# A change to a kernel

A Trainium2 kernel in raw Bass for eight cores. Each change is traced through the code before it is run; then its result is given, and at the end why.

## The inputs

The reference program's inputs, by name, type and shape, before any split over the cores:

~~~text
x: float32 [8, 224, 512]
ctx_1024: float32 [8, 750, 512]
L0_attn_Wq: float32 [512, 512]
L0_attn_Wkv_short: float32 [512, 1024]
L0_attn_Wkv_long: float32 [512, 1024]
L0_attn_Wo: float32 [512, 512]
L0_attn_mix_weight: float32 []
L0_attn_decay_factor: float32 []
L0_xattn_Wq: float32 [512, 512]
L0_xattn_Wkv: float32 [1024, 512]
L0_xattn_Wo: float32 [512, 512]
L0_ffn_router_w: float32 [512, 4]
L0_ffn_router_b: float32 [4]
L0_ffn_wq: float32 [4, 512, 512]
L0_ffn_bq: float32 [4, 512]
L0_ffn_wk: float32 [4, 512, 512]
L0_ffn_bk: float32 [4, 512]
L0_ffn_wv: float32 [4, 512, 512]
L0_ffn_bv: float32 [4, 512]
L0_ffn_wo: float32 [4, 512, 512]
L0_ffn_bo: float32 [4, 512]
~~~

## The kernel

This version passes the check below. Parts that the changes do not touch are left out, as marked.

~~~python
from contextlib import ExitStack
import concourse.bass as bass
from concourse import mybir
ALU = mybir.AluOpType
ACT = mybir.ActivationFunctionType
AX = mybir.AxisListType
F32 = mybir.dt.float32
F32R = mybir.dt.float32r
CORES, L, D, H, E, C = 8, 224, 512, 16, 4, 750
HD = D // H
T = L // 2
QT = L // T
KC = D // 128
M = KC
R = 128 // HD
# ... lines 16 to 22 left out
NST = 2
NPV = 2
SPLIT_ROWS = 3 * HD
DMA = 16
class BankRing:
    def __init__(self, tiles, order, new_sem, name):
        self.tiles, self.at = tiles, {job: i for i, job in enumerate(order)}
# ... lines 30 to 43 left out
class Chain:
    def __init__(self, eng, sem):
        self.eng, self.sem, self.k = eng, sem, 0
    def add(self, ins):
# ... lines 48 to 65 left out
class Stage:
    def __init__(self, name, new_sem, passes, key_tiles, key_size, scale, slots, score_jobs, max_row, rows):
        self.passes, self.kt, self.ks, self.scale, self.slots = passes, key_tiles, key_size, scale, slots
        self.score_jobs, self.max_row, self.rows = score_jobs, max_row, rows
        self.tiles = passes * R * key_tiles
        self.pv_uses = 1 + passes * R
        def s(what):
            return new_sem(f"{name}_{what}")
        self.loaded = s("loaded")
        self.normed = s("normed")
        self.high_ready = s("high_ready")
        self.stack_ready = [s(f"stack_ready{r}") for r in range(R)]
        self.score_ready = s("score_ready")
        self.score_read = s("score_read")
        self.max_turned = s("max_turned")
        self.max_in_stack = s("max_in_stack")
        self.st_ready = s("st_ready")
        self.exp_done = s("exp_done")
        self.p_used = s("p_used")
        self.pv_free = s("pv_free")
        self.dve_chain = s("dve_chain")
        self.o_ready = s("o_ready")
# ... lines 88 to 91 left out
    for job in jobs:
# ... lines 93 to 97 left out
        for j, job in enumerate(jobs):
# ... lines 99 to 111 left out
        mm = pe.matmul(o, a, b, start=(i == 0), stop=(i == len(products) - 1))
    return mm
def pe_channels(pe, ring, job, j, w, xnt, tiles=range(2), half_way=None):
    for c in tiles:
# ... lines 116 to 118 left out
        mm = pe_products(pe, ring.bank(job)[:, c * L:(c + 1) * L],
                         [([part[:, k, m * 128:(m + 1) * 128] for part in w], [part[:, k, :] for part in xnt])
                          for k in range(KC)], half_way if c == 0 else None)
        if c == 1:
            mm.then_inc(ring.ready, 1)
def pe_values(pe, ring, job, t, w, src, size):
    take_bank(pe, ring, job)
    pe_products(pe, ring.bank(job)[0:size, :],
                [([part[:, k, t * size:(t + 1) * size] for part in src], [part[:, k, :] for part in w])
                 for k in range(KC)]).then_inc(ring.ready, 1)
# ... lines 129 to 131 left out
def pe_take_scores(pe, g, n, k):
    if k == 0:
        pe.wait_ge(g.exp_done, n * g.tiles + NST)
    elif k >= NST:
        pe.wait_ge(g.score_read, n * g.score_jobs + (k - NST + 1))
def pe_scores(pe, g, st, n, p, r, j, q_stack, k_stack, rows, decay):
    job = (p * R + r) * (M // 2) + j
    pe_take_scores(pe, g, n, job)
    for a in range(2):
        for q in range(QT):
            o = st[job % NST][0:T, a, q * L:(q + 1) * L]
            mm = pe.matmul(o, q_stack[0:rows, r, 2 * j + a, q * T:(q + 1) * T], k_stack[0:rows, r, 2 * j + a, :],
# ... lines 144 to 147 left out
def pe_turn_maxima(pe, g, n, pv, neg_max, ident):
    pe.wait_ge(g.score_read, (n + 1) * g.score_jobs)
    pe.wait_ge(g.pv_free, n * g.pv_uses + 1)
    for p in range(g.passes):
        for q in range(QT):
            mm = pe.transpose(pv[0][0:H, p * L + q * T:p * L + (q + 1) * T], neg_max[:, p, q, :], ident[0:T, 0:T])
    mm.then_inc(g.max_turned, 1)
def pe_value_products(pe, g, bank, r, t, ones, v, p, with_sums=True):
    for sums in range(1 + with_sums):
        for m in range(M):
            head = R * m + r
            left = ones[0:g.ks, :] if sums else v[0:g.ks, t, head * HD:(head + 1) * HD]
# ... lines 160 to 166 stand in the diff
        if i >= NST:
            fill(i - NST)
        pe.wait_ge(g.exp_done, n * g.tiles + (i + 1))
        if i < g.tiles:
            p, r, t = tiles[i]
            for m in range(M):
                o = st[i % NST][0:g.ks, m // 2, (m % 2) * L:(m % 2 + 1) * L]
                mm = pe.matmul(o, k_stacks[p][0:g.rows[p], r, m, t * g.ks:(t + 1) * g.ks],
                               q_stack[0:g.rows[p], r, m, :], start=True, stop=not decays[p])
# ... lines 176 to 187 stand in the diff
    for r in range(R):
        group_done(q, r)
        mm = pe.matmul(ring.bank(job)[0:T, 0:D // 2], o[:, r, q * T:(q + 1) * T], w[:, r, columns(h)],
                       start=(r == 0), stop=(r == R - 1))
# ... lines 192 to 204 left out
    return slice(h * (D // 2), (h + 1) * (D // 2))
def halves_of_rows():
    return [slice(q, q + 1) for q in range(QT)]
def act_transposed(act, ring, job, j, xnt):
# ... lines 209 to 220 stand in the diff
        c.normalised += 1
        dve.bn_aggr(c.mean_var[:, q, :], c.stats[:, q, 0:groups, :].rearrange("p g s -> p (g s)")
                    ).then_inc(c.root_in, 1)
    veps, root, inv, rstd, step = (t[:, rows] for t in (c.veps, c.root, c.inv, c.rstd, c.step))
    dve.wait_ge(c.root_in, c.normalised)
    chain.add(dve.tensor_scalar(veps, c.mean_var[:, rows, 1], EPS, None, ALU.add))
    dve.wait_ge(c.root_out, c.normalised)
    chain.link(dve.reciprocal(inv, root))
    for q in range(rows.start, rows.stop):
        chain.add(dve.scalar_tensor_tensor(out=c.step[:, q:q + 1], in0=c.inv[:, q:q + 1], scalar=c.veps[:, q:q + 1],
                                           in1=c.inv[:, q:q + 1], op0=ALU.mult, op1=ALU.mult))
    chain.wait()
    chain.link(dve.tensor_scalar(step, step, -0.5, 1.5, ALU.mult, ALU.add))
# ... lines 234 to 238 left out
def dve_maxima(dve, g, st, n, p, r, j, neg_max):
    job = (p * R + r) * (M // 2) + j
    dve.wait_ge(g.score_ready, n * g.score_jobs + (job + 1))
    dve.tensor_reduce(neg_max[:, p, :, M * r + 2 * j:M * r + 2 * j + 2], st[job % NST][0:T, :, 0:2 * L]
                      .rearrange("p a (q n) -> p q a n", q=QT), AX.X, ALU.max, negate=True
                      ).then_inc(g.score_read, 1)
def dve_max_rows(dve, g, n, pv, max_row):
    dve.wait_ge(g.max_turned, n + 1)
    dve.tensor_copy(max_row[:, 0:g.passes, :].rearrange("h p n -> h (p n)"), pv[0][0:H, 0:g.passes * L]
                    ).then_inc(g.pv_free, 1)
def dve_residual(dve, normed, chain, ring, stage, c):
    for q, rows in enumerate(halves_of_rows()):
        for h in range(2):
            job, part = f"{stage}.out{2 * q + h}", c.x_sb[:, q, columns(h)]
            wait_done(dve, ring, job)
            dve.tensor_tensor(part, part, ring.bank(job)[0:T, 0:D // 2], ALU.add).then_inc(ring.freed(job), 1)
            wait_read(dve, ring, job)
            chain.add(dve.bn_stats(c.stats[:, q, h, :], part))
# ... lines 257 to 263 stand in the diff
            group = p * R + r
# ... lines 265 to 270 stand in the diff
                                     in1=bank[:, 0:L], op0=ALU.mult, op1=ALU.mult).then_inc(g.pv_free, 1)
            dve.wait_ge(g.pv_free, 3 + group)
            if p:
                o_chain.link(dve.tensor_tensor(o, o, weighted[:], ALU.add))
def dve_norm_split(dve, g, n, chain, o_chain, pv, recip, weighted, o_split, ahead_of):
    for r in range(R):
        bank = pv[r % NPV]
        ahead_of(r)
        dve.wait_ge(g.p_used, n * g.tiles + ((r + 1) * g.kt + g.slots))
        spans = [slice(0, L)] if r < R - 1 else [slice(q * T, (q + 1) * T) for q in range(QT)]
        for span in spans:
            high, low = o_split[:, 0, r, span], o_split[:, 1, r, span]
            chain.link(dve.reciprocal(recip[:, span], bank[:, L:2 * L][:, span]))
            dve.tensor_tensor(high, recip[:, span], bank[:, span], ALU.mult)
            product = dve.tensor_tensor(weighted[:, span], recip[:, span], bank[:, span], ALU.mult)
# ... lines 286 to 290 left out
            o_chain.link(dve.tensor_tensor(low, weighted[:, span], high.bitcast(F32), ALU.subtract))
def load_max_rows(eng, g, n, q_stack, max_row):
    eng.wait_ge(g.pv_free, n * g.pv_uses + 2)
    for p in range(g.passes):
        row = g.max_row + p
        eng.dma_start(q_stack[row:row + 1, :, :, :].rearrange("o r m n -> o (r m) n").bitcast(F32),
                      max_row[:, p, :].bitcast(F32)).then_inc(g.max_in_stack, DMA)
def load_stack(eng, ready, r, stack, high, low, high_blocks, low_block):
    src = slice(HD * r, HD * (r + 1))
    for block in high_blocks:
        eng.dma_start(stack[HD * block:HD * (block + 1), r, :, :].bitcast(F32), high[src, :, :].bitcast(F32)
                      ).then_inc(ready, DMA)
    eng.dma_start(stack[HD * low_block:HD * (low_block + 1), r, :, :].bitcast(F32), low[src, :, :].bitcast(F32)
# ... lines 304 to 315 left out
class Common:
    def __init__(self, nc, ctx):
        def sb(name, shape, dt=F32):
            return ctx.enter_context(nc.sbuf_tensor(name, shape, dt))
        self.bank_pair = ctx.enter_context(nc.psum_tensor("bank", [128, NA, 512], F32))
        self.bank = [self.bank_pair[:, i, :] for i in range(NA)]
        self.st_all = ctx.enter_context(nc.psum_tensor("st", [128, 2 * NST, 512], F32))
        self.st = [self.st_all[:, 2 * i:2 * i + 2, :] for i in range(NST)]
        self.pv = [ctx.enter_context(nc.psum_tensor(f"pv{i}", [128, 512], F32)) for i in range(NPV)]
# ... lines 325 to 338 left out
        self.router_w, self.router_bias = sb("router_w", [128, KC, E]), sb("router_bias", [T, E])
# ... lines 340 to 342 left out
        self.new_sem = lambda name: ctx.enter_context(nc.semaphore(name))
# ... lines 344 to 346 left out
        self.ones = sb("ones", [128, HD])
# ... lines 348 to 350 left out
        with ExitStack() as raw_scope:
            self.w = raw_scope.enter_context(nc.sbuf_tensor("w", [128, 5, KC, D], F32))
        self.w_split = sb("w_split", [128, 5, KC, D], F32R)
        self.raw_loaded = [ctx.enter_context(nc.semaphore(f"raw_loaded{i}")) for i in range(RAWS)]
        with ExitStack() as first_scope:
            self.w_first = [first_scope.enter_context(nc.sbuf_tensor(f"w_first_{half}", [128, KC, D], F32R))
                            for half in ("high", "low")]
def attentions(nc, c, x_in, a_weights, mix, decay, dist_in, ident_in, ctx_in, x_weights, cos_in, sin_in, rot_in,
               e_weights, router_w, router_b, value_bias):
    with ExitStack() as ctx:
        def sb(name, shape, dt=F32, scope=ctx):
            return scope.enter_context(nc.sbuf_tensor(name, shape, dt))
        new_sem = c.new_sem
        def outs(stage):
            return [f"{stage}.out{i}" for i in range(2 * QT)]
        names_a = ("q", "ks", "kl")
        split_a = [f"a.{name}{j}" for name in names_a for j in range(2)]
        values_a = [f"a.{name}{q}" for name in ("vs", "vl") for q in range(QT)]
        along_scores = ["x.k0", "x.k1", "x.rk0", "x.k2", "x.rk1", "x.k3", "x.rk2", "x.k4"]
        at_turn = ["x.rk3", "x.k5"]
        along_tiles = {0: ["x.rk4", "x.k6"], 2: ["x.rk5", "x.k7"], 4: ["x.rk6"], 6: ["x.rk7"]}
# ... lines 372 to 374 left out
        order = (["a.xnt0", "a.xnt1"] + split_a + values_a + along_scores + at_turn
                 + [job for jobs in along_tiles.values() for job in jobs] + at_join + outs("a") + at_norm
                 + ["x.xnt0", "x.xnt1"] + queries_x + ["x.rq0", "x.rq1"] + at_stack
                 + along_x + ["x.max0"] + outs("x"))
        turned = [job for job in order if job[:3] in ("x.r",) or job[2] == "r"]
# ... lines 380 to 386 stand in the diff
        x_loaded = [new_sem(f"a_x_loaded{q}") for q in range(QT)]
        knobs_loaded, dist_loaded = new_sem("a_knobs_loaded"), new_sem("a_dist_loaded")
        a_w_loaded = {name: new_sem(f"a_w_loaded_{name}") for name in ("q", "ks", "vs", "kl", "vl", "out")}
        x_w_loaded = {name: new_sem(f"x_w_loaded_{name}") for name in ("q", "k", "v", "out")}
        ctx_loaded = new_sem("x_ctx_loaded")
# ... lines 392 to 403 left out
        summed = new_sem("x_summed")
# ... lines 405 to 410 left out
        with ExitStack() as raw_scope:
            ctx_raw = sb("x_ctx", [128, KC, C], F32, raw_scope)
        ctx_low = sb("x_ctx_low", [128, KC, C], F32R)
        with ExitStack() as bias_scope:
            dist, distances = sb("a_dist", [T, QT, L], F32, bias_scope), sb("a_distances", [T, QT, L], F32R, bias_scope)
        q_raw, diagonal, rot = sb("x_q_raw", [128, M, L]), sb("a_diagonal", [T, T], F32R), sb("x_rot", [128, 128])
        q_stack = sb("q_stack", [128, R, M, L], F32R)
        o_sb = sb("o", [128, R, L])
        xnt_rot = sb("xnt_rot", [128, KC * L])
        xnt = xnt_rot[:].rearrange("p (k n) -> p k n", k=KC)
        sin_part = xnt_rot[:].rearrange("p (s n) -> p s n", s=2)
        recip, weighted = sb("recip", [128, L]), sb("weighted", [128, L])
# ... lines 423 to 425 left out
        knobs, alpha = sb("a_knobs", [128, 2]), sb("a_alpha", [128, 2])
        slope, slope_high, is_flat = sb("a_slope", [128, 1]), sb("a_slope_high", [128, 1], F32R), sb("a_is_flat", [128, 1])
        key_scale, exp_scale = sb("a_key_scale", [128, 1]), sb("a_exp_scale", [128, 1])
        with ExitStack() as early_scope:
            w_halves = [[sb(f"a_w_{half}{i}", [128, KC, D], F32R, early_scope) for half in ("high", "low")]
# ... lines 431 to 437 stand in the diff
            high = {name: sb(f"a_{name}_high", [128, M, L], F32R, self_scope) for name in names_a}
            low = {name: sb(f"a_{name}_low", [128, M, L], F32R, self_scope) for name in names_a}
            k_stacks = [sb(f"a_k_stack{p}", [128, R, M, L], F32R, self_scope) for p in range(2)]
            vs = [sb(f"a_v{p}", [T, QT, D], F32, self_scope) for p in range(2)]
        ctx_high = sb("x_ctx_high", [128, KC, C], F32R)
        v = sb("x_v", [CK, CKT, D])
        q_high = sb("x_q_high", [128, M, L], F32R)
        k_stack = sb("x_k_stack", [128, R, M, C], F32R)
        a_w = {name: w[:, i, :, :] for i, name in enumerate(("q", "ks", "kl", "out"))} | {
            name: w_values[name][:] for name in w_values}
        x_w = {name: w[:, i, :, :] for name, i in (("k", 4), ("q", 0), ("v", 1), ("out", 2))}
        x_high, x_low = ({name: c.w_split[:, i, :, :] for name, i in places}
                         for places in ((("k", 2), ("v", 4)), (("k", 4), ("v", 1))))
        split_weights = ["ks", "kl", "vs", "vl"]
        a_w_parts = {name: w_halves[i % 2] for i, name in enumerate(split_weights)}
        split_behind = {None: "ks", "a.q1": "kl", "a.ks1": "vs", "a.kl1": "vl"}
        decays = [(diagonal, distances), None]
# ... lines 455 to 458 left out
        p_x, pair_space = spaces[:x.slots], spaces[x.slots:x.slots + 2]
        x_pairs = x.tiles // 2 - 1
        def rotated(job):
            j = int(job[-1])
            if job[3] == "q":
                part = slice(2 * j, 2 * j + 2)
                cos_j, sin_j = (t[:, 0:L].unsqueeze(1).broadcast_to([128, 2, L]) for t in (cos, sin))
                return q_raw[:, part, :], q_high[:, part, :], cos_j, sin_j, 2 * L
# ... lines 467 to 472 left out
        def steps_of(job):
            return [(job, k) for k in range(1 if job[2] == "r" else KC)]
        def spread(jobs, places):
            steps = [step for job in jobs for step in steps_of(job)]
            return [steps[i * len(steps) // places:(i + 1) * len(steps) // places] for i in range(places)]
        beside_a = spread(along_scores, jobs_a)
# ... lines 479 to 483 left out
        for i in range(R * group_tiles):
            x_order.append(("tile", i))
            left = jobs_x - first_mixed
            jobs = [("job", first_mixed + k) for k in range(i * left // mixed_tiles, (i + 1) * left // mixed_tiles)
# ... lines 488 to 490 left out
            issued = first_mixed + min(i + 1, mixed_tiles) * left // mixed_tiles
# ... lines 492 to 496 left out
        spare = NST
        def job_slot(k):
            return k % NST if k < first_mixed else (spare if (k - first_mixed) % 2 else NST - 1)
# ... lines 500 to 507 left out
        def _(sp):
# ... lines 509 to 531 left out
            for r in range(R):
                load_stack(sp, a.stack_ready[r], r, q_stack, high["q"], low["q"], *Q_BLOCKS)
                load_stack(sp, a.stack_ready[r], r, k_stacks[0], high["ks"], low["ks"], *K_BLOCKS)
            sp.wait_ge(long_ready[R - 1], DMA * long_loads)
            load(a_w["out"], a_weights["out"], a_w_loaded["out"])
            load_max_rows(sp, a, 0, q_stack, max_row)
# ... lines 538 to 543 left out
            sp.wait_ge(a.p_used, a.tiles + a.slots)
# ... lines 545 to 547 left out
            sp.wait_ge(low_ready, len(context_keys))
# ... lines 549 to 551 left out
            for r in range(R):
                load_stack(sp, x.stack_ready[r], r, q_stack, q_high, q_raw, *Q_BLOCKS)
            for r in range(R):
# ... lines 555 to 558 left out
                sp.dma_start(q_stack[x.max_row:x.max_row + 1, r, :, :].bitcast(F32),
# ... lines 560 to 564 left out
        def _(pool):
            pool.memset(c.eps[:], EPS).then_inc(c.eps_set, 1)
            pool.memset(c.nothing[:], 0.0).then_inc(c.nothing_set, 1)
            pool.memset(c.ones[:], 1.0).then_inc(constants_set, 1)
            pool.memset(one_row[:], 1.0).then_inc(constants_set, 1)
            pool.wait_ge(constants_set, 2)
            pool.memset(k_stacks[1][SPLIT_ROWS:SPLIT_ROWS + 1, :, :, :].bitcast(F32), 0.0
# ... lines 572 to 574 left out
            for r in range(R):
                load_stack(pool, long_ready[r], r, k_stacks[1], high["kl"], low["kl"], *K_BLOCKS)
# ... lines 577 to 580 left out
                pool.tensor_tensor(raw, raw, cos_j, ALU.mult).then_inc(cos_ready, 1)
            def split_sum(job):
                raw, high_part, _, _, _ = rotated(job)
                done = turned.index(job) + 1
                pool.wait_ge(summed, done)
# ... lines 586 to 597 stand in the diff
            for job in turned_queries:
                cosines(job)
            for k in range(x_pairs):
                pool.wait_ge(x.exp_done, 2 * (2 * k + 2))
                if k >= len(pair_space):
                    pool.wait_ge(pair_summed, k - len(pair_space) + 1)
                pool.tensor_tensor(pair_space[k % len(pair_space)][0:CK], p_x[2 * k % x.slots][0:CK],
                                   p_x[(2 * k + 1) % x.slots][0:CK], ALU.add).then_inc(pair_added, 1)
        @block.scalar
        def _(act):
            act.sem_inc(a.exp_done, NST)
            def evacuate(job):
# ... lines 610 to 615 left out
                if stage == "a" and what in names_a:
                    if what == "ks":
                        act.wait_ge(bias_ready, 1)
                    act.activation(high[what][:, 2 * j:2 * j + 2, :].rearrange("p c n -> p (c n)"),
                                   bank[:, 0:2 * L], ACT.Identity,
                                   scale=key_scale[:, 0:1] if what == "ks" else 1.0).then_inc(a.high_ready, 1)
                    return
                if stage == "a":
                    to, source = vs[what == "vl"][:, j, :], bank[0:T, :]
                elif what == "v":
                    to, source = v[:, j, :], bank[0:CK, :]
                elif what == "q":
                    to, source = q_raw[:, 2 * j:2 * j + 2, :].rearrange("p c n -> p (c n)"), bank[:, 0:2 * L]
# ... lines 629 to 646 left out
            def round_context(tiles):
                for k in tiles:
                    act.copy(ctx_high[:, k, :], ctx_raw[:, k, :]).then_inc(ctx_rounded, 1)
            for job in split_a:
                evacuate(job)
                round_behind(job)
                if job == "a.kl0":
                    act.wait_ge(x_w_loaded["k"], DMA)
                    act.wait_ge(a_w_split, split_weights.index("kl") + 1)
# ... lines 656 to 666 left out
            act.activation(alpha[:, 0:1], knobs[:, 0:1], ACT.Exp, scale=-1.0).then_inc(mix_in, 1)
            evacuate_all(along_scores + at_turn)
            def behind_exps(i):
                evacuate_all(along_tiles.get(i - NST, ()))
                k, rest = divmod(i - 7, 2)
# ... lines 672 to 679 stand in the diff
            evacuate_all(at_norm)
            act.wait_ge(summed, len(context_keys))
            evacuate_all(["x.xnt0", "x.xnt1"] + queries_x)
            for job in turned_queries:
                raw, high_part, _, _, _ = rotated(job)
                act.wait_ge(summed, turned.index(job) + 1)
# ... lines 686 to 689 left out
            for i in range(x.tiles):
                act.wait_ge(x.p_used, i + 1)
                if 0 <= (i - x.slots) // 2 < x_pairs:
                    act.wait_ge(pair_added, (i - x.slots) // 2 + 1)
                p_banks, st_banks = (p_x[i % x.slots][0:CK].rearrange("p (a b) n -> p a (b n)", a=2),
                                     c.st[tile_slot(i)][0:CK, :, 0:2 * L])
                if i < mixed_tiles:
                    for h in range(2):
                        act.wait_ge(x.st_ready, 2 * i + h + 1)
                        act.activation(p_banks[:, h, :], st_banks[:, h, :], ACT.Exp, scale=x.scale
                                       ).then_inc(x.exp_done, 1)
                else:
                    act.wait_ge(x.st_ready, 2 * (i + 1))
                    act.activation(p_banks, st_banks, ACT.Exp, scale=x.scale).then_inc(x.exp_done, 2)
                if i in first_weight_at:
                    k = first_weight_at.index(i)
# ... lines 706 to 709 left out
        def _(dve):
            chain = Chain(dve, a.dve_chain)
            dve.sem_inc(a.pv_free, 1)
            def sin_half(job):
                j = turned.index(job)
                _, _, _, sin_j, size = rotated(job)
                wait_done(dve, ring, job)
                if j >= 2:
                    dve.wait_ge(summed, j - 1)
                dve.tensor_tensor(blocks(sin_part[:, j % 2, 0:size], job), blocks(ring.bank(job)[:, 0:size], job),
                                  sin_j, ALU.mult).then_inc(ring.freed(job), 1)
            def rotate(job):
                j = turned.index(job)
# ... lines 723 to 725 left out
                dve.tensor_tensor(raw, raw, blocks(sin_part[:, j % 2, 0:size], job), ALU.add).then_inc(summed, 1)
# ... lines 727 to 731 left out
            for q in range(QT):
                dve.wait_ge(x_loaded[q], DMA)
                chain.add(dve.bn_stats(c.stats[:, q, 0, :], c.x_sb[:, q, :]))
# ... lines 735 to 737 left out
            def prepare_bias():
# ... lines 739 to 747 left out
                chain.link(dve.tensor_copy(key_scale[:], exp_scale[:]))
                chain.link(dve.reciprocal(exp_scale[:], key_scale[:]))
                dve.tensor_scalar(exp_scale[:], exp_scale[:], a.scale, None, ALU.mult).then_inc(bias_ready, 1)
# ... lines 751 to 755 left out
            def split_behind_job(job):
                if job in split_behind:
                    name = split_behind[job]
                    high_part, low_part = a_w_parts[name]
                    dve.wait_ge(a_w_rounded, split_weights.index(name) + 1)
# ... lines 761 to 766 left out
            for i, job in enumerate(split_a):
                name, part = job[2:-1], slice(2 * int(job[-1]), 2 * int(job[-1]) + 2)
                dve.wait_ge(a.high_ready, i + 1)
                dve.scalar_tensor_tensor(
                    out=low[name][:, part, :].rearrange("p c n -> p (c n)"), in0=ring.bank(job)[:, 0:2 * L],
                    scalar=key_scale[:, 0:1] if name == "ks" else 1.0,
# ... lines 773 to 781 left out
            for k in range(KC):
# ... lines 783 to 785 left out
            fed = [[job for job, _ in steps if job in turned] for steps in beside_a]
            for i in range(jobs_a):
                dve_maxima(dve, a, c.st, 0, i // (R * M // 2), i // (M // 2) % R, i % (M // 2), c.neg_max)
# ... lines 789 to 792 left out
            dve_max_rows(dve, a, 0, c.pv, max_row)
            dve.wait_ge(mix_in, 1)
            chain.link(dve.tensor_scalar(alpha[:, 0:1], alpha[:, 0:1], 1.0, None, ALU.add))
            chain.link(dve.reciprocal(alpha[:, 0:1], alpha[:, 0:1]))
            chain.link(dve.tensor_scalar(alpha[:, 1:2], alpha[:, 0:1], -1.0, 1.0, ALU.mult, ALU.add))
            for job in fed[-2]:
                rotate(job)
            rotate_all(fed[-1] + at_turn)
            def rotations(group):
# ... lines 802 to 808 stand in the diff
            for job in turned_queries:
                rotate(job)
            for i, job in enumerate(turned_queries):
                raw, high_part, _, _, _ = rotated(job)
                dve.wait_ge(q_high_ready, i + 1)
                dve.tensor_tensor(raw, raw, high_part.bitcast(F32), ALU.subtract).then_inc(q_low_ready, 1)
            def invert(group, span):
                if group < R - 1:
                    dve.wait_ge(pair_summed, (group + 1) * group_tiles // 2)
                else:
                    dve.wait_ge(x.p_used, x.tiles + x.slots)
                if group:
                    dve.wait_ge(x.pv_free, group)
                dve.reciprocal(recip[:, span], c.pv[group % NPV][:, L:2 * L][:, span]).then_inc(x.o_ready, 1)
            def divide(group):
                dve.wait_ge(x.o_ready, len(halves) * (group + 1))
                dve.tensor_tensor(o_sb[:, group, :], recip[:], c.pv[group % NPV][:, 0:L], ALU.mult
# ... lines 826 to 852 left out
            for q, half in enumerate(halves):
                invert(R - 1, half)
                dve.wait_ge(x.o_ready, len(halves) * (R - 1) + (q + 1))
                dve.tensor_tensor(o_sb[:, R - 1, half], recip[:, half], c.pv[(R - 1) % NPV][:, half], ALU.mult
# ... lines 857 to 859 left out
        def _(pe):
            pe.sem_inc(a.p_used, a.slots)
            pe.sem_inc(x.p_used, x.slots)
# ... lines 863 to 868 left out
            def step(job, k):
                j, bank = int(job[-1]), ring.bank(job)
                if k == 0:
                    if job == "x.k0":
                        pe.wait_ge(ctx_split, KC)
                        pe.wait_ge(x_w_split["k"], 1)
                    if job == "x.v0":
                        pe.wait_ge(x_w_split["v"], KC)
# ... lines 877 to 889 left out
                elif job[2] == "k":
                    m, part = j // 2, slice((j % 2) * HALF, (j % 2 + 1) * HALF)
                    m, part = j // 2, slice((j % 2) * (C - CHUNK), (j % 2) * (C - CHUNK) + CHUNK)
                    last = k == KC - 1
# ... lines 894 to 896 left out
                else:
                    last = k == KC - 1
# ... lines 899 to 903 left out
            def steps(jobs):
                for job in jobs:
                    for _, k in steps_of(job):
                        step(job, k)
            def idle(bank, products):
                pe_keep_busy(pe, c, bank, products)
            def tokens(g, stage, between, behind):
                pe_transpose(pe, ring, [f"{stage}.xnt{j}" for j in range(2)], g.normed, c.xn, c.ident,
                             lambda: idle(c.pv[0], between))
                idle(c.pv[0], behind)
# ... lines 914 to 918 left out
            for job in split_a:
# ... lines 920 to 923 left out
                else:
                    pe.wait_ge(xnt_split, 1)
                    pe.wait_ge(a_w_split, split_weights.index(name) + 1)
                    pe_channels(pe, ring, job, j, a_w_parts[name], xnt_parts)
            for job in values_a:
                name, j = job[2:-1], int(job[-1])
                pe.wait_ge(a_w_split, split_weights.index(name) + 1)
                pe_values(pe, ring, job, j, a_w_parts[name], xnt_parts, T)
            pe.wait_ge(bias_ready, 3)
            for i in range(jobs_a):
# ... lines 934 to 936 left out
                pe_scores(pe, a, c.st, 0, p, r, j, q_stack, k_stacks[p], SPLIT_ROWS, decays[p])
                for job, k in beside_a[i]:
                    step(job, k)
            pe_turn_maxima(pe, a, 0, c.pv, c.neg_max, c.ident)
# ... lines 941 to 948 stand in the diff
                for h in range(2):
                    pe_output_part(pe, ring, "a", q, h, a_w["out"], o_sb,
                                   lambda q, r: pe.wait_ge(a.o_ready, r + 1))
            steps(at_norm)
            idle(c.pv[0], 3)
# ... lines 954 to 957 left out
            steps(turned_queries + at_stack)
            idle(c.pv[0], 6)
            def score_job(k):
# ... lines 961 to 966 left out
                if job_slot(k) == spare:
                    for job in along_x[-1], "x.max0":
                        wait_read(pe, ring, job)
                    done = [i for what, i in x_order[:x_order.index(("job", k))] if what == "turn" and i]
                    if done:
                        pe.wait_ge(turn_read, done[-1])
                for h in range(2):
                    mm = pe.matmul(job_banks(k)[0:T, h, 0:CHUNK],
                                   q_stack[0:SPLIT_ROWS, r, m, q * T:(q + 1) * T],
                                   k_stack[0:SPLIT_ROWS, r, m, h * (C - CHUNK):h * (C - CHUNK) + CHUNK],
# ... lines 977 to 980 left out
            def turn(r):
# ... lines 982 to 984 left out
                else:
                    issued = [k for what, k in x_order[:x_order.index(("turn", r))] if what == "job"]
# ... lines 987 to 993 left out
            def score_tile(i):
                r, t = divmod(i, group_tiles)
                if i == 0:
                    idle(c.pv[0], 6)
# ... lines 998 to 1001 left out
                elif i == mixed_tiles:
                    pe.wait_ge(x.score_read, slot_user(NST - 1, jobs_x) + 1)
                elif i > mixed_tiles:
                    pe.wait_ge(x.exp_done, 2 * (i - 1))
                for m in range(M):
                    if 0 < i < mixed_tiles and m % 2 == 0:
                        pe.wait_ge(x.exp_done, 2 * (i - 1) + m // 2 + 1)
# ... lines 1009 to 1013 left out
            def value_tile(i):
                r, t = divmod(i, group_tiles)
                pe.wait_ge(x.exp_done, 2 * (i + 1))
# ... lines 1017 to 1067 left out
def experts(nc, c, weights, bq_in, bk_in, bo_in, out):
    with ExitStack() as ctx:
        def sb(name, shape, dt=F32):
            return ctx.enter_context(nc.sbuf_tensor(f"e_{name}", shape, dt))
        def new_sem(name):
            return c.new_sem(f"e_{name}")
# ... lines 1074 to 1076 left out
        slots = 3
        scale = 0.5
# ... lines 1079 to 1103 left out
        st_ready, exp_done, p_used = new_sem("st_ready"), new_sem("exp_done"), new_sem("p_used")
# ... lines 1105 to 1113 left out
        p_sb = sb("p", [128, slots, R, 2, L])
        o_split = sb("o_split", [128, 2, 2, M, L], F32R)
        recip = sb("recip", [128, L])
# ... lines 1117 to 1166 left out
        def _(act):
# ... lines 1168 to 1192 left out
            def exps(e, i):
                n = turns * e + i
                act.wait_ge(st_ready, n + 1)
                if n >= slots:
                    act.wait_ge(p_used, 2 * (n - slots + 1))
                act.activation(p_sb[0:T, n % slots].rearrange("p r a n -> p r (a n)"), c.st_all[0:T, :, 0:2 * L],
                               ACT.Exp, bias=mask[:, e, i % QT:i % QT + 1], scale=scale).then_inc(exp_done, 1)
            for b in range(2):
                act.wait_ge(c.turned, b + 1)
                act.copy(halves_of_banks(xnt[:, 0, :, :])[:, b, :], c.st[0][:, b, 0:2 * L]).then_inc(split_high, 1)
            round_weight(0, 1)
            for b in range(2):
                act.wait_ge(split, b + 1)
                act.copy(halves_of_banks(raw[:])[:, b, :], c.st[0][:, b, 0:2 * L]).then_inc(raw_ready, 1)
# ... lines 1207 to 1248 left out
        def _(dve):
# ... lines 1250 to 1261 left out
            for q in range(QT):
                ins = dve.tensor_tensor(logits[:, :, q:q + 1], c.pv[1][0:T, q * E:(q + 1) * E].unsqueeze(2),
# ... lines 1264 to 1298 left out
            def max_rows(e, pair):
                dve.wait_ge(max_turned, pairs * e + pair + 1)
                dve.tensor_copy(max_row[:, pair, :], c.pv[0][:, 0:L]).then_inc(max_copied, 1)
# ... lines 1302 to 1307 left out
            def add_output(e, q):
# ... lines 1309 to 1312 left out
                dve.scalar_tensor_tensor(out=c.x_sb[:, q, :], in0=ring.bank(job)[0:T, :],
                                         scalar=gate[:, e, q:q + 1], in1=c.x_sb[:, q, :],
                                         op0=ALU.mult, op1=ALU.add).then_inc(ring.freed(job), 1)
            def divide(e, m):
                bank = c.pv[m % NPV]
                high, low = o_split[:, e % 2, 0, m, :], o_split[:, e % 2, 1, m, :]
                pair, a = divmod(m, 2)
                dve.wait_ge(p_used, 2 * (turns * e + QT * (pair + 1) - 1) + a + 1)
# ... lines 1321 to 1325 left out
            def divide_last(k):
# ... lines 1327 to 1329 left out
                dve.wait_ge(p_used, 2 * (turns * last + QT * (pair + 1) - 1) + a + 1)
# ... lines 1331 to 1335 left out
            dve.tensor_copy(gate_rows[:].rearrange("e q n -> e (q n)"), c.pv[1][0:E, 0:L]).then_inc(gates_copied, 1)
# ... lines 1337 to 1364 left out
        def _(pe):
# ... lines 1366 to 1370 left out
            def wait_weight(e, i):
                if (e, i) != (0, 0):
                    pe.wait_ge(w_ready, WEIGHT_ORDER.index((e, i)))
            def do(job):
# ... lines 1375 to 1381 left out
                wait_weight(e, ["q", "k", "v", "out"].index(what))
# ... lines 1383 to 1389 left out
            def scores(e, j):
                pair, q = divmod(j, QT)
                n = turns * e + j
                if j == 0:
# ... lines 1394 to 1397 left out
                    if e:
                        pe.wait_ge(exp_done, n)
                else:
                    pe.wait_ge(score_read, n)
                for a in range(2):
                    m = 2 * pair + a
                    for r in range(R):
                        pe.matmul(c.st_all[0:T, r, a * L:(a + 1) * L],
                                  qk["q"][rows_of(r), e % 2, m, q * T:(q + 1) * T],
                                  qk["k"][rows_of(r), e % 2, m, :], start=(a == 0), stop=False,
                                  skip_group_check=True)
# ... lines 1409 to 1424 left out
            def score_tile(e, i):
# ... lines 1426 to 1430 left out
                else:
                    pe.wait_ge(exp_done, n)
                if t == 0 and pair:
                    pe.wait_ge(max_copied, pairs * (e + 1))
                for a in range(2):
                    m = 2 * pair + a
                    for r in range(R):
                        pe.matmul(c.st_all[0:T, r, a * L:(a + 1) * L],
                                  qk["k"][rows_of(r), e % 2, m, t * T:(t + 1) * T],
                                  qk["q"][rows_of(r), e % 2, m, :], start=(a == 0), stop=False,
                                  skip_group_check=True)
                for a in range(2):
                    for r in range(R):
                        mm = pe.matmul(c.st_all[0:T, r, a * L:(a + 1) * L], picks[rows_of(r), 2 * pair + a, :],
                                       max_row[rows_of(r), pair, :], start=False, stop=True,
                                       skip_group_check=True)
                mm.then_inc(st_ready, 1)
            def value_tile(e, i):
# ... lines 1449 to 1454 left out
                pe.wait_ge(exp_done, n + 1)
                for a in range(2):
                    m = 2 * pair + a
                    g = M * e + m
                    if t == 0 and e == last and pair:
                        pe.wait_ge(last_divided, m - NPV + 1)
                    elif t == 0 and g >= NPV:
                        pe.wait_ge(o_ready, g - NPV + 1)
                    for sums in range(2):
                        for r in range(R):
                            head = R * m + r
                            left = c.ones[0:T, :] if sums else v[:, e % 2, t, head * HD:(head + 1) * HD]
# ... lines 1467 to 1469 left out
                    mm.then_inc(p_used, 1)
# ... lines 1471 to 1566 left out
def kernel(**inputs):
# ... lines 1568 to 1574 left out
        for core in range(CORES):
# ... lines 1576 to 1579 left out
    def get(name):
        return np.asarray(inputs[name])
# ... lines 1582 to 1632 left out
~~~

## The check

Each version is built for the chip and then run in the instruction-level simulator with its race detector on. The run must end, and the outputs must be finite and agree with the reference within bounds. A version can fail by a data race, a semaphore race, a deadlock, NaN or inf, wrong values, a read of memory that it has not written, or a refusal by the build. The simulator fills memory that was never written with NaN and refuses most reads of bytes that still belong to an earlier tile.

## Change 1, to the kernel above

~~~diff
--- before.py
+++ after.py
@@ -160,7 +160,7 @@
             mm = pe.matmul(bank[HD * m:HD * (m + 1), sums * L:(sums + 1) * L], left, p[0:g.ks, m, :],
                            start=(t == 0 and not sums), stop=(t == g.kt - 1), skip_group_check=True)
     mm.then_inc(g.p_used, 1)
-def pe_attend(pe, g, n, st, pv, ones, q_stack, k_stacks, vs, p_sb, decays, fill):
+def pe_attend(pe, g, n, st, pv, ones, q_stack, k_stacks, vs, p_tiles, decays, fill, groups_added, added, summed):
     pe.wait_ge(g.max_in_stack, DMA * g.passes * (n + 1))
     tiles = [(p, r, t) for p in range(g.passes) for r in range(R) for t in range(g.kt)]
     for i in range(g.tiles + NST):
@@ -176,12 +176,22 @@
                 if decays[p]:
                     mm = attention_bias(decays[p], o, pe, t)
             mm.then_inc(g.st_ready, 1)
+        if i >= 2 * NST and i % NST == 0:
+            group = (i - 2 * NST) // g.kt
+            if group < groups_added:
+                pe.wait_ge(added, group + 1)
+                for m in range(M):
+                    mm = pe.matmul(pv[group % NPV][HD * m:HD * (m + 1), L:2 * L], ones[0:g.ks, :],
+                                   p_tiles[(i - 2 * NST) % g.slots][0:g.ks, m, :], start=False, stop=True,
+                                   skip_group_check=True)
+                mm.then_inc(summed, 1)
         if i >= NST:
-            p, r, t = tiles[i - NST]
-            group = p * R + r
+            pas, r, t = tiles[i - NST]
+            group = pas * R + r
             if t == 0:
                 pe.wait_ge(g.pv_free, n * g.pv_uses + max(2, group + 1))
-            pe_value_products(pe, g, pv[group % NPV], r, t, ones, vs[p], p_sb[:, (i - NST) % g.slots, :, :])
+            pe_value_products(pe, g, pv[group % NPV], r, t, ones, vs[pas], p_tiles[(i - NST) % g.slots],
+                              group >= groups_added)
 def pe_output_part(pe, ring, stage, q, h, w, o, group_done):
     job = f"{stage}.out{2 * q + h}"
     take_bank(pe, ring, job)
@@ -209,12 +219,15 @@
     wait_done(act, ring, job)
     act.copy(xnt[:, 2 * j:2 * j + 2, :].rearrange("p c n -> p (c n)"), ring.bank(job)[:, 0:2 * L]
              ).then_inc(ring.freed(job), 1)
-def act_exps(act, g, n, st, p_sb, scale_of, behind):
+def act_exps(act, g, n, st, p, scale_of, behind, groups_added, added, summed):
     for i in range(g.tiles):
         behind(i)
         act.wait_ge(g.st_ready, n * g.tiles + (i + 1))
         act.wait_ge(g.p_used, n * g.tiles + (i + 1))
-        act.activation(p_sb[0:g.ks, i % g.slots, :, :].rearrange("p (a b) n -> p a (b n)", a=2),
+        group = (i - g.slots) // g.kt
+        if 0 <= group < groups_added:
+            act.wait_ge(added if i % g.kt else summed, group + 1)
+        act.activation(p[i % g.slots][0:g.ks].rearrange("p (a b) n -> p a (b n)", a=2),
                        st[i % NST][0:g.ks, :, 0:2 * L], ACT.Exp, scale=scale_of(i)).then_inc(g.exp_done, 1)
 def dve_scale_rows(dve, chain, c, rows, groups):
     for q in range(rows.start, rows.stop):
@@ -257,7 +270,7 @@
         chain.wait()
         dve_scale_rows(dve, chain, c, rows, 2)
         dve_norm_rows(dve, normed, c, rows)
-def dve_norm_groups(dve, g, chain, pv, recip, weighted, o_sb, factors, ahead_of):
+def dve_norm_groups(dve, g, chain, pv, recip, weighted, o_sb, factors, ahead_of, groups_added, summed):
     o_chain = Chain(dve, g.o_ready)
     for p in range(g.passes):
         for r in range(R):
@@ -265,6 +278,8 @@
             bank = pv[group % NPV]
             ahead_of(group)
             dve.wait_ge(g.p_used, (group + 1) * g.kt + g.slots)
+            if group < groups_added:
+                dve.wait_ge(summed, group + 1)
             chain.link(dve.reciprocal(recip[:], bank[:, L:2 * L]))
             o = o_sb[:, r, :]
             dve.scalar_tensor_tensor(out=weighted[:] if p else o, in0=recip[:], scalar=factors[p],
@@ -380,7 +395,7 @@
         context_keys, turned_queries = ([job for job in turned if job[3] == what] for what in "kq")
         ring = BankRing(c.bank, order, new_sem, "ax")
         jobs_a, jobs_x = 2 * R * M // 2, H * QT
-        a = Stage("a", new_sem, 2, QT, T, float(HD) ** -0.5, 3, jobs_a, SPLIT_ROWS, [SPLIT_ROWS + 1, SPLIT_ROWS + 2])
+        a = Stage("a", new_sem, 2, QT, T, float(HD) ** -0.5, 4, jobs_a, SPLIT_ROWS, [SPLIT_ROWS + 1, SPLIT_ROWS + 2])
         x = Stage("x", new_sem, 1, CKT, CK, 1.0, 4, jobs_x, SPLIT_ROWS, [SPLIT_ROWS + 1])
         a_loads, long_loads, x_loads = 6, 3, 6
         long_ready = [new_sem(f"a_long_ready{r}") for r in range(R)]
@@ -431,7 +446,10 @@
                         for i in range(2)]
             xnt_parts = [sb(f"a_xnt_{half}", [128, KC, L], F32R, early_scope) for half in ("high", "low")]
         cos, sin = sb("x_cos", [128, C]), sb("x_sin", [128, C])
-        p_sb = sb("p", [128, a.slots, M, L])
+        p_sb = sb("p", [128, a.slots - 1, M, L])
+        p_a = [p_sb[:, i, :, :] for i in range(a.slots - 1)] + [q_raw[:]]
+        a_groups = a.tiles // a.kt - 1
+        a_added, a_summed = new_sem("a_pair_added"), new_sem("a_pair_summed")
         k_raw, k_high = sb("x_k_raw", [128, M, C]), sb("x_k_high", [128, M, C], F32R)
         with ExitStack() as self_scope:
             w_values = {name: sb(f"a_w_{name}", [128, KC, D], F32, self_scope) for name in ("vs", "vl")}
@@ -586,12 +604,25 @@
                 pool.tensor_copy(high_part, raw).then_inc(x.high_ready, 1)
                 pool.wait_ge(x.high_ready, done)
                 pool.tensor_tensor(raw, raw, high_part.bitcast(F32), ALU.subtract).then_inc(low_ready, 1)
+            def add_pair(group):
+                i = a.kt * group
+                pool.wait_ge(a.exp_done, NST + i + a.kt)
+                pool.wait_ge(a.p_used, a.slots + i + 1)
+                first, second = (p_a[(i + t) % a.slots][0:T] for t in range(a.kt))
+                pool.tensor_tensor(first, first, second, ALU.add).then_inc(a_added, 1)
             cosines(context_keys[0])
             for job, following in zip(context_keys, context_keys[1:] + [None]):
+                if following == context_keys[-1]:
+                    add_pair(0)
                 if following:
                     cosines(following)
+                else:
+                    add_pair(1)
                 split_sum(job)
+            for group in range(2, a_groups - KC):
+                add_pair(group)
             for k in range(KC):
+                add_pair(a_groups - KC + k)
                 pool.wait_ge(x_w_rounded["v"], k + 1)
                 pool.tensor_tensor(x_low["v"][:, k, :], x_w["v"][:, k, :], x_high["v"][:, k, :].bitcast(F32),
                                    ALU.subtract).then_inc(x_w_split["v"], 1)
@@ -672,8 +703,8 @@
                 if 0 <= k < KC and not rest:
                     act.wait_ge(x_w_loaded["v"], DMA)
                     act.copy(x_high["v"][:, k, :], x_w["v"][:, k, :]).then_inc(x_w_rounded["v"], 1)
-            act_exps(act, a, 0, c.st, p_sb, lambda i: exp_scale[0:T, 0:1] if i < a.tiles // 2 else a.scale,
-                     behind_exps)
+            act_exps(act, a, 0, c.st, p_a, lambda i: exp_scale[0:T, 0:1] if i < a.tiles // 2 else a.scale,
+                     behind_exps, a_groups, a_added, a_summed)
             evacuate_all(at_join)
             act_roots(act, c, halves_of_rows())
             act.activation(table_fetched[:], c.ident[0:T, 0:1], ACT.Exp)
@@ -802,7 +833,8 @@
                 for tile, jobs in along_tiles.items():
                     if tile // a.kt == group:
                         rotate_all(jobs)
-            dve_norm_groups(dve, a, chain, c.pv, recip, weighted, o_sb, (alpha[:, 0:1], alpha[:, 1:2]), rotations)
+            dve_norm_groups(dve, a, chain, c.pv, recip, weighted, o_sb, (alpha[:, 0:1], alpha[:, 1:2]), rotations,
+                            a_groups, a_summed)
             dve_residual(dve, x.normed, chain, ring, "a", c)
             for job in turned_queries:
                 sin_half(job)
@@ -941,8 +973,8 @@
             steps(at_turn)
             pe.wait_ge(constants_set, 3)
             pe.wait_ge(a_rows_set, 2 * DMA)
-            pe_attend(pe, a, 0, c.st, c.pv, c.ones, q_stack, k_stacks, vs, p_sb, decays,
-                      lambda i: steps(along_tiles.get(i, ())))
+            pe_attend(pe, a, 0, c.st, c.pv, c.ones, q_stack, k_stacks, vs, p_a, decays,
+                      lambda i: steps(along_tiles.get(i, ())), a_groups, a_added, a_summed)
             steps(at_join)
             pe.wait_ge(a_w_loaded["out"], DMA)
             for q in range(QT):
~~~

### Trace

1. The hunks, in order.
 - `pe_value_products`/`pe_attend`: `p_tiles` replaces `p_sb`. A separate sums matmul into `pv[...][.., L:2*L]` is added for groups below `groups_added`. It waits on `added` and increments `summed`. Value products take `with_sums = group >= groups_added`.
 - `act_exps`: the target is `p[i % g.slots]`, with extra waits on `added` or `summed`.
 - `dve_norm_groups`: an extra wait on `summed`.
 - Stage `a`: slots go from 3 to 4.
 - Buffers: `p_sb` keeps 3 slots, `p_a` adds `q_raw[:]` as the fourth, `a_groups` is new, and there are two new semaphores, `a_pair_added` and `a_pair_summed`.
 - Pool: `add_pair`, called within the rotation loop, in a loop of its own and within the `v` split loop.
 - Callers on ACT, DVE and PE pass the new arguments.

2. Constants: T = 112, QT = 2, R = 4, M = 4, KC = 4. Stage `a` has 2 passes and kt = 2, so 16 tiles and 8 groups, and `a_groups = 16 // 2 - 1` = 7. Groups 0 to 6 are added on Pool, and group 7 keeps its direct sums. `p_sb` is `a.slots - 1` = 3 slots, the same size as before, so no SBUF growth comes from it.

3. Is `q_raw` a legal fourth slot? It is `[128, M, L]` F32, the shape of one `p_sb` slot. ACT writes rows 0:112 by Exp, then PE and Pool read `[0:T]`, so the rows read are those written. Its next owner is ACT's evacuation of the `x.q` jobs, in `evacuate_all(["x.xnt0", "x.xnt1"] + queries_x)`, after the PE result of those jobs. The PE matmuls for them follow all stage-a value products, and the Trainium skill states that matmuls complete in program order. Pool's last read of `q_raw` is in group 5 and is covered by `added`, which PE waits on. This closes.

4. PSUM bits. For group 0, `start=(t == 0 and not sums)` is set for each m on quadrant m of `pv[0]`, clearing that quadrant of the bank. Tile 1 accumulates in columns 0:224. The later sums matmul has `start=False` on columns 224:448, whose bits are clear, so it overwrites. The Trainium skill on PSUM gives exactly that for a matmul without `first_mm`. The bank's next start is for group 2 at i = 6, behind `pv_free`. This closes.

5. Indices of the sums. At i = 4: group 0, slot `(4 - 4) % 4` = 0, value tiles 0 and 1 issued at i = 2 and 3. At i = 10: group 3, slot 2. At i = 16: group 6, slot 0. Pool's `first` for group g is slot 2g % 4, which agrees. At i = 17 the odd index skips the block, and group 7 sums directly.

6. Slot reuse and in-place add. `a.p_used` starts at 4, so Exp i waits for value tile i - 4. For i = 4 ACT also waits `summed >= 1`, for i = 5 `added >= 1`, for i = 15 `(15 - 4) // 2` = 5, so `added >= 6`. Below i = 4 the group is negative and skipped. The add overwrites `first` only after `a.p_used >= a.slots + i + 1`, which is value tile i done, and after `a.exp_done >= NST + i + 2`, both Exps done. `second` is only read on both sides. The data hazards close; what remains is whether every wait can be met.

7. Pool's program order. `context_keys` is taken from `order`: `x.rk0` to `x.rk2` from `along_scores`, `x.rk3` from `at_turn`, `x.rk4` to `x.rk7` from `along_tiles`, eight jobs. `if following == context_keys[-1]: add_pair(0)` is true when the pair is (`x.rk6`, `x.rk7`). The trip before it, (`x.rk5`, `x.rk6`), ends in `split_sum(x.rk5)`. So `add_pair(0)` lies behind `pool.wait_ge(summed, done)` with done = `turned.index("x.rk5") + 1` = 6. That `summed` is `x_summed`.

8. Who brings `x_summed` to 6? The increment stands in `rotate`: `dve.tensor_tensor(raw, raw, ...).then_inc(summed, 1)`, one per turned job on DVE. Before `dve_norm_groups`, DVE rotates the `fed` jobs and `at_turn`, that is up to `x.rk3`: value 4. Then `rotations(group)` rotates the jobs with `tile // a.kt == group`. Keys 0, 2, 4, 6 over kt = 2 give `x.rk4` in group 0, `x.rk5` in group 1, `x.rk6` in group 2 and `x.rk7` in group 3. So group 0's `ahead_of` raises it to 5, and the sixth increment is issued only in `ahead_of(1)`.

9. Can DVE reach `ahead_of(1)`? In trip group 0, after `ahead_of(0)`, it waits `g.p_used >= 2 + 4` = 6, which value tiles 0 and 1 meet at PE's i = 2 and 3. It then meets the new `dve.wait_ge(summed, group + 1)`, here `a_summed >= 1`. The engine's stream runs in order, so `rotate(x.rk5)` stays behind this wait.

10. Who raises `a_summed`? Only PE's sums matmul, first at i = 4. There PE runs `fill(2)` (`x.rk5`, `x.k7`), waits for `exp_done >= 5`, issues the scores of tile 4, and then waits `added >= 1`. The only increment of `a_added` is in `add_pair`, whose first call is `add_pair(0)`.

11. Question: does the cycle open anywhere? PE at i = 4 needs `a_added >= 1` from Pool. Pool at `split_sum(x.rk5)` needs `x_summed >= 6` from DVE. DVE in group 0 needs `a_summed >= 1` from PE. The part of `rotate_all` left out (lines 727 to 731) acts on the jobs passed to it, and for group 0 those are `x.rk4` and `x.k6`. Having PE's `x.rk5` product ready at i = 4 does not help, because the DVE instruction that adds it is never issued. ACT joins at Exp 4 on `a_summed >= 1`. Slot timing does not matter: each wait is fixed in its stream, so no schedule avoids it.

12. Remaining places. `add_pair(1)` stands before `split_sum(x.rk7)`, which needs `x_summed` = 8 from `rotations(3)`; it already lies behind `split_sum(x.rk6)`, which needs 7 from `rotations(2)`, after group 1's norm needs `a_summed >= 2`. So the same kind of cycle would occur for pair 1. The `v` loop's adds 3 to 6 come before waits on `x_w_rounded["v"]`, which ACT raises among its Exps; those adds read nothing of the same trip's rounding.
 Operands: the Pool add is SBUF to SBUF in F32, legal for an engine without PSUM access, with both inputs starting at partition 0.

13. Ranking. The buffers, bits and slot counts check out in steps 3 to 6. The three-engine cycle of steps 7 to 11 is certain on every schedule and is met at the fifth tile of the first attention, before any output is written. The forecast is a deadlock: PE on `a_pair_added`, DVE on `a_pair_summed`.

Verdict before the run: it deadlocks (chance of passing: 4 in 100).

### Result

The version failed with a data race.

~~~text
RaceCondition: Single-core race (core 0)
READ(a_distances) without proper synchronization with prior op WRITE(x_q_raw) which is Activation instruction #37, but this READ is only synchronized with Activation instructions through #36.
Prior Instruction I-439 : ACT Activation wait:S[a_p_used]>=4 out=[dt.float32@x_q_raw_set:[[896, 112], [1, 896]]] in=[dt.float32@st_set+1024:[[2048, 112], [512, 2], [1, 448]], 0, dt.float32@a_exp_scale_set:[[1, 112], [1, 1]], 0] func=ActivationFunctionType.Exp  update:S[a_exp_done]++1
Current Instruction I-2072 :  PE Matmult out=[dt.float32@st_set:[[2048, 112], [1, 224]]] in=[dt.float32r@a_distances_set:[[448, 112], [1, 224]], dt.float32r@a_diagonal_set:[[112, 112], [1, 112]]] start_tensor_calc=False stop_tensor_calc=True tile_size=(128, 128) tile_position=(0, 0) 
~~~

## Trying a fix

PE's I-2072, a decay matmul, reads `a_distances`; ACT's I-439, an Exp, wrote `x_q_raw`, and PE is ordered only through Activation #36. `bias_scope` closes before `q_raw` is allocated: `dist` and `distances` take 1792 bytes each, `q_raw` 3584, so they share bytes. `+ [q_raw[:]]` puts Exp 3 there while pass 0 still has decay tiles 4 to 7. Step 3 missed this overlap; waiting would leave distances overwritten. The slot needs dead bytes: `high["q"]` has the shape, and its loads precede the scores, likely by left-out waits. By the printed sizes only `v` in `attentions` reuses it, after attention. Steps 7 to 11 then apply. `cosines("x.rk6")` likely also waits for PE's later product. Pairs 0, 1 and 2 must precede the turns of `x.rk6`, `x.rk7` and the last split.

~~~diff
--- before.py
+++ after.py
@@ -448,5 +448,4 @@
         cos, sin = sb("x_cos", [128, C]), sb("x_sin", [128, C])
         p_sb = sb("p", [128, a.slots - 1, M, L])
-        p_a = [p_sb[:, i, :, :] for i in range(a.slots - 1)] + [q_raw[:]]
         a_groups = a.tiles // a.kt - 1
         a_added, a_summed = new_sem("a_pair_added"), new_sem("a_pair_summed")
@@ -458,4 +457,5 @@
             k_stacks = [sb(f"a_k_stack{p}", [128, R, M, L], F32R, self_scope) for p in range(2)]
             vs = [sb(f"a_v{p}", [T, QT, D], F32, self_scope) for p in range(2)]
+        p_a = [p_sb[:, i, :, :] for i in range(a.slots - 1)] + [high["q"][:].bitcast(F32)]
         ctx_high = sb("x_ctx_high", [128, KC, C], F32R)
         v = sb("x_v", [CK, CKT, D])
@@ -613,12 +613,12 @@
             cosines(context_keys[0])
             for job, following in zip(context_keys, context_keys[1:] + [None]):
-                if following == context_keys[-1]:
-                    add_pair(0)
+                if following in context_keys[-2:]:
+                    add_pair(context_keys.index(following) - len(context_keys) + 2)
                 if following:
                     cosines(following)
                 else:
-                    add_pair(1)
+                    add_pair(2)
                 split_sum(job)
-            for group in range(2, a_groups - KC):
+            for group in range(3, a_groups - KC):
                 add_pair(group)
             for k in range(KC):
~~~

The fourth slot no longer touches the distances, and no buffer grows. Pool now adds pair 0 after splitting `x.rk4`, pair 1 after `x.rk5` and pair 2 after `x.rk6`; each following turn then finds the PE and DVE steps it needs. Pairs 3 to 6 stay in the `v` loop, so each of the seven is added once. The risks are left-out waits on the query loads and another owner of `high["q"]`. A pass is likelier than not. Chance of passing: 77 in 100.

The patched version passed the check.

The pass bears out that the three hunks together suffice: the first two move the fourth slot, the third moves Pool's adds. The patched version was not run on a chip. The patch cures the overlap and keeps the fourth slot and all seven adds. Neither part ran alone, so no run showed the deadlock. That only `v` in `attentions` reuses the bytes takes 750 keys on at most 128 partitions, hence a `CKT` of at least 6; `CK` and `CKT` themselves stand in left-out lines. The query-load and `cosines` waits were guesses from left-out lines. Nothing of the change is given up: pairs 0, 1 and 2 each move one key split earlier.

## Why change 1 failed

A buffer allocated after a scope closes may hold that scope's bytes, so its new first write must follow the old owner's last use. Before the change `q_raw` was written by evacuating `queries_x`, after the first attention. Ordering alone would not help: tile 5 waits for Exp 3 and still needs its distances. The second rule: an in-order stream must not put the add that PE awaits behind a split that needs PE's later result.

The trace in hindsight. Step 3 failed. It asked about the "next owner" of `q_raw` and wrote "This closes", without asking who held the bytes earlier. The `bias_scope` lines above the allocation, with `decays`, showed a previous owner still read in pass 0. Step 6's "The data hazards close" inherited the error.

Step 13 repeated it ("The buffers, bits and slot counts check out") and so forecast the deadlock. Step 10 had itself placed tile 4's scores, which include the bias read, before PE's wait on `added`, so the race comes sooner.

The cycle of steps 7 to 11 survives a recount, but no run showed it, since the race ended the simulation. The patched version lacks it: `add_pair(0)` follows `split_sum` of `x.rk4`, so it lies behind a count of 5, which `ahead_of(0)` supplies.

To carry over. When a change writes an existing SBUF buffer earlier than before, look for closed allocation scopes just above it and check that the previous tile's last use precedes the new first write, as well as checking the next owner.
